# A change to a kernel

A Trainium2 kernel in Tile. Each change is traced through the code before it is run; then its result is given, and at the end why.

## The inputs

The reference program's inputs, by name, type and shape:

~~~text
x: float32 [64, 32, 256]
ctx_1024: float32 [64, 257, 256]
mask_BxS2_bk0: bool [64, 257]
L0_xattn_rms_scale: float32 [256]
L0_xattn_q_w: float32 [4, 256, 64]
L0_xattn_kv_w: float32 [2, 1, 256, 64]
L0_xattn_out_w: float32 [4, 64, 256]
L0_attn_Wq: float32 [256, 256]
L0_attn_Wk: float32 [256, 256]
L0_attn_Wv: float32 [256, 256]
L0_attn_Wo: float32 [256, 256]
L0_attn_qn_w: float32 [16]
L0_attn_kn_w: float32 [16]
L0_ffn_Wg: float32 [256, 8]
L0_ffn_W1: float32 [8, 256, 512]
L0_ffn_W2: float32 [8, 512, 256]
L1_xattn_Wq_c: float32 [256, 256]
L1_xattn_bq_c: float32 [256]
L1_xattn_Wk_s: float32 [256, 256]
L1_xattn_bk_s: float32 [256]
L1_xattn_Wv_s: float32 [256, 256]
L1_xattn_bv_s: float32 [256]
L1_xattn_Wq_s: float32 [256, 256]
L1_xattn_bq_s: float32 [256]
L1_xattn_Wk_c: float32 [256, 256]
L1_xattn_bk_c: float32 [256]
L1_xattn_Wv_c: float32 [256, 256]
L1_xattn_bv_c: float32 [256]
L1_xattn_Wg: float32 [256, 512]
L1_xattn_bg: float32 [256]
L1_attn_Q_w: float32 [16, 256, 64]
L1_attn_Q_b: float32 [16, 64]
L1_attn_K_w: float32 [16, 256, 64]
L1_attn_K_b: float32 [16, 64]
L1_attn_V_w: float32 [16, 256, 64]
L1_attn_V_b: float32 [16, 64]
L1_attn_O_w: float32 [16, 64, 256]
L1_attn_O_b: float32 [256]
L1_ffn_Wr: float32 [256, 8]
L1_ffn_br: float32 [8]
L1_ffn_W_up: float32 [4, 256, 682]
L1_ffn_b_up: float32 [4, 682]
L1_ffn_W_down: float32 [8, 682, 256]
L1_ffn_b_down: float32 [8, 256]
L2_xattn_tab_g: float32 [256]
L2_xattn_tab_b: float32 [256]
L2_xattn_vid_g: float32 [256]
L2_xattn_vid_b: float32 [256]
L2_xattn_Wq: float32 [256, 768]
L2_xattn_Wk: float32 [256, 768]
L2_xattn_Wv: float32 [256, 768]
L2_xattn_q_g: float32 [768]
L2_xattn_q_b: float32 [768]
L2_xattn_k_g: float32 [768]
L2_xattn_k_b: float32 [768]
L2_xattn_Wo: float32 [768, 256]
L2_xattn_bo: float32 [256]
L2_attn_norm_g: float32 [256]
L2_attn_norm_b: float32 [256]
L2_attn_Wq: float32 [256, 1024]
L2_attn_Wkv: float32 [256, 2048]
L2_attn_q_scale: float32 [64]
L2_attn_k_scale: float32 [64]
L2_attn_null_kv: float32 [16, 4, 64]
L2_attn_Wout: float32 [1024, 256]
L2_ffn_w1_w: float32 [1024, 256]
L2_ffn_w1_s: float32 [1024]
L2_ffn_w2_w: float32 [1024, 256]
L2_ffn_w2_s: float32 [1024]
L2_ffn_h1_w: float32 [1024, 1024]
L2_ffn_h1_s: float32 [1024]
L2_ffn_h2_w: float32 [1024, 1024]
L2_ffn_h2_s: float32 [1024]
L2_ffn_w3_w: float32 [256, 1024]
L2_ffn_w3_s: float32 [256]
L3_xattn_Wq: float32 [256, 256]
L3_xattn_bq: float32 [256]
L3_xattn_Wk: float32 [256, 256]
L3_xattn_bk: float32 [256]
L3_xattn_Wv: float32 [256, 256]
L3_xattn_bv: float32 [256]
L3_xattn_Wo: float32 [256, 256]
L3_xattn_bo: float32 [256]
L3_attn_Wq: float32 [1024, 256]
L3_attn_Wk: float32 [1024, 256]
L3_attn_Wv: float32 [1024, 256]
L3_attn_Wo: float32 [256, 1024]
L3_attn_bo: float32 [256]
L3_ffn_packed_weight: int32 [16384]
L3_ffn_weight_scale: float32 [1]
L3_ffn_bias: float32 [256]
~~~

## The kernel

This version passes the check below. Parts that the changes do not touch are left out, as marked.

~~~python
import math
from contextlib import ExitStack, contextmanager
import numpy as np
import concourse.bass as bass
import concourse.tile as tile
from concourse import mybir
from concourse.masks import make_identity
F32 = mybir.dt.float32
I32 = mybir.dt.int32
U8 = mybir.dt.uint8
U32 = mybir.dt.uint32
AF = mybir.ActivationFunctionType
# ... lines 13 to 15 left out
B, T, S, D = 64, 32, 257, 256
NT = B * T // 128
# ... lines 18 to 23 left out
LN_EPS = 1e-5
# ... lines 25 to 29 left out
SLOTS = 23
RSQRT_SEED = 0x5F3759DF
N_SLOTS = 7
# ... lines 33 to 132 left out
def _routing():
    k, n = np.arange(128)[:, None], np.arange(128)[None, :]
    before = (k < n).astype(np.float32)
    tiles = ((n > k) & ((n - k) % 8 == 0)).astype(np.float32)
# ... lines 137 to 139 left out
    slot = np.broadcast_to(np.arange(SLOTS, dtype=np.float32), (128, SLOTS))
# ... lines 141 to 143 left out
def _host(i):
# ... lines 145 to 149 left out
    lo, hi, _ = _interp()
# ... lines 151 to 233 left out
def skewed(bodies):
    waiting = [g if isinstance(g, tuple) else (k, g) for k, g in enumerate(bodies)]
    waiting.sort(key=lambda g: g[0])
    step = waiting[0][0]
    live = []
    while waiting or live:
        while waiting and waiting[0][0] == step:
            live.append(waiting.pop(0)[1])
        live = [g for g in live if next(g, "end") != "end"]
        step += 1
class Perceiver:
    def __init__(self, ctx, tc, a):
# ... lines 246 to 249 left out
        self.wpool = ctx.enter_context(tc.tile_pool(name="weights", bufs=N_SLOTS))
# ... lines 251 to 260 left out
        self.ctx_st = self.sb(self.const, [128, 2 * B, 6], "ctx_st")
        self.ctx_st_x = self.sb(self.const, [B, 1, 6], "ctx_st_x")
        self.k_wT = self.sb(self.const, [128, 6, D], "k_wT")
# ... lines 264 to 266 left out
        dram = ctx.enter_context(tc.tile_pool(name="rows_d", bufs=1, space=bass.MemoryType.DRAM))
# ... lines 268 to 274 left out
    def as_written(self, *engines):
        nc = self.nc
        block = nc.cur_bb
        first = block.bb.instructions[-1]
        yield
        assert nc.cur_bb is block
        traced = block.bb.instructions
        start = next(k for k in reversed(range(len(traced))) if traced[k] is first) + 1
        engines = [e.engine for e in engines]
        last = {}
        for ins in traced[start:]:
            if ins.engine not in engines:
                continue
            if ins.engine in last:
                self.tc.add_manual_dep(
                    ins,
                    last[ins.engine].name,
                    mybir.DependencyInfo(mybir.DependencyClass.NoSync, mybir.DependencyReason.DATA),
                    reason="as_written",
                )
            last[ins.engine] = ins
    def sb(self, pool, shape, tag, dtype=F32, bufs=None):
        self.n_tiles += 1
        return pool.tile(shape, dtype, tag=tag, name=f"{tag}_{self.n_tiles}", bufs=bufs)
    def weight(self, src, k=None):
# ... lines 300 to 309 left out
    def col(self, name, c=0, n=1):
        at = COL[name][0] + c
        return self.cols[:, at : at + n]
    def table(self, name):
        at, n = CON[name]
# ... lines 315 to 331 left out
        for _ in range(4):
# ... lines 333 to 337 left out
    def normalized(self, pool, src, tag, eps=LN_EPS, out=None):
        nc = self.nc
        p, n = src.shape
        st = self.sb(pool, [p, 6], "ln_st")
        nc.vector.bn_stats(st, src)
        mv = self.sb(pool, [p, 2], "ln_mv")
        nc.vector.bn_aggr(mv, st)
        r = self.rsqrt(pool, mv[:, 1:2], eps, "ln_r")
        if out is None:
            out = self.sb(pool, [p, n], tag)
        nc.vector.tensor_scalar(out, src, mv[:, 0:1], r, ALU.subtract, ALU.mult)
        return out
    def transposed(self, ps, src, tag, n=2):
# ... lines 351 to 354 left out
    def mm(self, out, pairs):
        last = len(pairs) - 1
        for j, (l, r) in enumerate(pairs):
            self.nc.tensor.matmul(out, lhsT=l, rhs=r, start=j == 0, stop=j == last)
# ... lines 359 to 361 left out
    def layer_input(self, pool, ps, i, tag):
        n = self.normalized(pool, self.x[:, i, :], "n")
        pt = self.transposed(ps, n, tag)
        nT = self.sb(pool, [128, 2, 128], "nT")
# ... lines 366 to 370 left out
        src = self.a["ctx"][b]
# ... lines 372 to 380 left out
    def softmax_257(self, pool, src, scale=1.0, mx=None):
# ... lines 382 to 396 left out
    def keys_first(self, pool, ps, e, tag="pt"):
# ... lines 398 to 420 left out
    def mean_square(self, pool, st, tag):
        nc = self.nc
        p, n, _ = st.shape
# ... lines 424 to 433 left out
    def l0_xattn(self):
# ... lines 435 to 437 left out
        with ExitStack() as st:
            one = st.enter_context(tc.tile_pool(name="l0x_1", bufs=1))
            dram = st.enter_context(tc.tile_pool(name="l0x_d", bufs=1, space=bass.MemoryType.DRAM))
# ... lines 441 to 468 left out
            s1 = self.sb(one, [128, 2], "s1")
# ... lines 470 to 541 left out
            def queries(i):
# ... lines 543 to 558 left out
                nT = self.sb(pool, [128, 2, 128], "nT")
# ... lines 560 to 575 left out
            def context(n):
# ... lines 577 to 583 left out
                for c in range(2):
                    m = 2 * n + c
                    py = self.sb(ps, [128, D + 1 + 64], "y", bufs=3)
# ... lines 587 to 627 left out
                py = self.sb(ps, [128, D], "m", bufs=2)
# ... lines 629 to 636 left out
    def l0_attn(self):
# ... lines 638 to 640 left out
        with ExitStack() as st:
# ... lines 642 to 662 left out
            def turned(i):
                pt = self.sb(ps, [128, 2, 128], "m")
                self.transposed_into(pt, t_n[i], 2)
                nT = self.sb(pool, [128, 2, 128], "nT")
                nc.scalar.copy(nT, pt)
                t_nT[i] = nT
            def projected(i):
                nT, v = t_nT[i], vs[i % 4]
# ... lines 671 to 692 left out
            def heads_first(i):
# ... lines 694 to 697 left out
                for hh in range(2):
                    nc.scalar.activation(
# ... lines 700 to 702 left out
                        scale=kw[:, hh : hh + 1],
# ... lines 704 to 747 left out
            def output(i):
                py = self.sb(ps, [128, D], "o")
                self.mm(py, [(t_o[i][:, k, :], wo[:, k, :]) for k in range(4)])
                nc.vector.tensor_tensor(self.x[:, i, :], self.x[:, i, :], py, ALU.add)
# ... lines 752 to 772 left out
    def heads_softmax(self, pool, src, bd, scale, plus=0.0):
# ... lines 774 to 782 left out
        nc.scalar.activation(e, e, AF.Exp, scale=scale)
# ... lines 784 to 791 left out
    def routing_tables(self, one):
# ... lines 793 to 796 left out
        before = self.sb(one, [128, 264], "rt_before", BF16)
# ... lines 798 to 804 left out
        return dict(
# ... lines 806 to 810 left out
            slot=t[:, 328 : 328 + SLOTS],
# ... lines 812 to 814 left out
    def probabilities(self, one, pool, ps, wr, br, rows):
        nc = self.nc
        pl = self.sb(ps, [128, NT, 8], "l", bufs=1)
        for i in range(NT):
            self.normalized(pool, self.x[:, i, :], "n", out=rows[:, i, 0:D])
            pt = self.transposed(ps, rows[:, i, 0:D], "m")
            nT = self.sb(pool, [128, 2, 128], "nT")
# ... lines 822 to 852 left out
                [(tab["before"], masks[:, j].rearrange("p i e -> p (i e)")), (t, tab["tiles"])],
# ... lines 854 to 858 left out
        at = self.sb(pool, [128, 8], "pl_at", I32)
# ... lines 860 to 880 left out
        above = self.sb(one, [128, 8], "pl_above")
# ... lines 882 to 892 left out
    def l0_ffn(self):
        nc, tc, a = self.nc, self.tc, self.a
        wg = self.weight(a["l0f_wg"], 2)
        with ExitStack() as st:
            one = st.enter_context(tc.tile_pool(name="l0f_1", bufs=1))
            dram = st.enter_context(tc.tile_pool(name="l0f_d", bufs=1, space=bass.MemoryType.DRAM))
# ... lines 899 to 909 left out
            with tc.tile_pool(name="l0r", bufs=3) as pool:
# ... lines 911 to 938 left out
            at = self.sb(one, [128, NT, 8], "at")
# ... lines 940 to 948 left out
            with tc.tile_pool(name="l2r", bufs=1) as rows:
# ... lines 950 to 952 left out
            nc.vector.tensor_tensor(past, bcast(end[0:1], 1, SLOTS), bcast(tab["slot"][0:1], 2, 8), ALU.is_le)
# ... lines 954 to 960 left out
            w1 = w[:, :, 0:1024].rearrange("p e (k f) -> p e k f", k=2)
            w2 = w[:, :, 1024:2048].rearrange("p e (k f) -> p e k f", k=4)
            for s in range(SLOTS):
# ... lines 964 to 967 left out
                xT = self.sb(pool, [128, 2, 128], "nT")
# ... lines 969 to 976 left out
                py = self.sb(ps, [128, D], "y")
# ... lines 978 to 989 left out
    def l1_xattn(self):
# ... lines 991 to 996 left out
        with ExitStack() as st:
# ... lines 998 to 1003 left out
            def product(dst, u, v):
                for o in range(2):
                    pp = self.sb(ps, [128, D], "m")
                    self.mm(pp, [(u[:, k, o * 128 : (o + 1) * 128], v[:, k, :]) for k in range(2)])
                    nc.vector.tensor_copy(dst[:, o, :], pp)
# ... lines 1009 to 1021 left out
            A = self.sb(one, [128, 2, D], "A")
# ... lines 1023 to 1026 left out
            Bm = self.sb(one, [128, 2, D], "B")
# ... lines 1028 to 1046 left out
            def body(i):
# ... lines 1048 to 1074 left out
                n, nT = self.layer_input(pool, ps, i, "m")
# ... lines 1076 to 1082 left out
                pb = self.sb(ps, [128, 1], "m")
# ... lines 1084 to 1102 left out
                for side in range(2):
                    for k in range(2):
                        for b in range(NB):
                            q = slice(b * T, (b + 1) * T)
                            at = slice(side * 128 + b * T, side * 128 + (b + 1) * T)
                            nc.tensor.matmul(
                                ps2[q, side, :], lhsT=qs[:, k, at], rhs=nT[:, k, q], start=k == 0, stop=k == 1
# ... lines 1110 to 1113 left out
                nc.vector.tensor_tensor(m2, m2, sh, ALU.subtract)
                e2 = self.sb(pool, [128, 2, T], "e2")
                nc.vector.tensor_tensor(e2, ps2, bcast(m2, 2, T), ALU.subtract)
                nc.scalar.activation(e2, e2, AF.Exp, scale=1.0 / 16)
# ... lines 1118 to 1122 left out
                nc.scalar.copy(eT, pe)
                s2 = self.sb(pool, [128, 2], "s2")
                nc.vector.tensor_reduce(s2, e2, AX.X, ALU.add)
                nc.vector.reciprocal(s2, s2)
                nc.vector.tensor_tensor(s2, s2, wtab, ALU.mult)
                p2 = self.sb(pool, [128, T], "p2")
                nc.vector.tensor_scalar(p2, e2[:, 0, :], s2[:, 0:1], None, ALU.mult)
                nc.vector.scalar_tensor_tensor(p2, e2[:, 1, :], s2[:, 1:2], p2, ALU.mult, ALU.add)
                bd = bds[i % 2]
                for b in range(NB):
                    q = slice(b * T, (b + 1) * T)
                    nc.vector.transpose(bd[q, b, :], p2[q])
                pu = self.sb(ps, [128, D], "m")
                for c in range(2):
                    for b in range(NB):
                        q = slice(b * T, (b + 1) * T)
# ... lines 1139 to 1147 left out
                nc.scalar.copy(wT, pw)
# ... lines 1149 to 1151 left out
                nc.scalar.copy(uT, puT)
                py = self.sb(ps, [128, 2, D], "m")
                for k in range(2):
                    nc.tensor.matmul(
                        py.rearrange("p a n -> p (a n)"),
# ... lines 1157 to 1161 left out
                for k in range(2):
                    nc.tensor.matmul(py[:, 1, :], lhsT=wT[:, k, :], rhs=VC[:, k, 1, :], start=False, stop=k == 1)
# ... lines 1164 to 1166 left out
                nc.vector.tensor_tensor(z, py[:, 1, :], bg, ALU.add)
                nc.scalar.activation(z, z, AF.Tanh, scale=0.5)
                c2s = self.sb(pool, [128, D], "c2s")
                nc.vector.tensor_tensor(c2s, py[:, 0, :], bvs, ALU.add)
                s2c = self.sb(pool, [128, D], "s2c")
                nc.vector.tensor_tensor(s2c, pz, bvc, ALU.add)
                nc.gpsimd.tensor_tensor(c2s, c2s, s2c, ALU.subtract)
# ... lines 1174 to 1178 left out
    def attn64(self, name, w, biases, rows, masked, plus):
# ... lines 1180 to 1182 left out
        G = 2
        with ExitStack() as st:
# ... lines 1185 to 1189 left out
            NG = NT // G
            nTs, qks, vs, pos = {}, {}, {}, {}
            def rows_of(g):
                return [self.normalized(pool, self.x[:, G * g + j, :], f"n{j}") for j in range(G)]
            def turned(g, ns):
                nT = self.sb(pool, [128, 2, G * 128], "nTg")
                for j in range(G):
                    pt = self.transposed(ps, ns[j], "m")
                    nc.scalar.copy(nT[:, :, j * 128 : (j + 1) * 128], pt)
                nTs[g] = nT
            def projected(g, k):
                wt = (wq, wk)[k]
                t = self.sb(pool, [128, 8, G * 128], "qk"[k])
                for c in range(8):
                    pp = self.sb(ps, [128, G * 128], "m")
                    self.mm(pp, [(wt[:, kk, c * 128 : (c + 1) * 128], nTs[g][:, kk, :]) for kk in range(2)])
                    if biases:
                        nc.scalar.activation(t[:, c, :], pp, AF.Identity, bias=self.col(biases[k], c))
                    else:
                        nc.scalar.copy(t[:, c, :], pp)
                qks[g, k] = t
            def value_rows(g, j):
                v = self.sb(pool, [128, 1024], "v", bufs=4)
                for hf in range(2):
                    pv = self.sb(ps, [128, 512], "m")
                    f = slice(hf * 512, (hf + 1) * 512)
                    self.mm(pv, [(nTs[g][:, k, j * 128 : (j + 1) * 128], wv[:, k, f]) for k in range(2)])
                    nc.scalar.copy(v[:, f], pv)
                vs[g, j] = v
            def scores(g, j):
                qT, kT = qks[g, 0], qks[g, 1]
                psc = self.sb(ps, [128, 2, 512], "s", bufs=1)
                for c in range(8):
                    for b in range(NB):
                        q = slice(b * T, (b + 1) * T)
                        at = slice(j * 128 + b * T, j * 128 + (b + 1) * T)
                        for hh in range(2):
                            r = slice(64 * hh, 64 * hh + 64)
# ... lines 1228 to 1240 left out
            def weighted(g, j):
                v, bd = vs[g, j], bds[j]
                po = self.sb(ps, [128, 8, 128], "o", bufs=1)
                for h in range(16):
                    r = slice(64 * (h % 2), 64 * (h % 2) + 64)
# ... lines 1246 to 1249 left out
                if biases:
                    nc.vector.tensor_tensor(oT, po, bcast(self.col(biases[2], 0, 8), 2, 128), ALU.add)
                else:
                    nc.scalar.copy(oT, po)
                pos[g, j] = oT
            def output(g, j):
                i, oT = G * g + j, pos[g, j]
                py = self.sb(ps, [128, D], "m")
                self.mm(py, [(oT[:, c, :], wo[:, c, :]) for c in range(8)])
                xi = self.x[:, i, :]
                nc.gpsimd.tensor_tensor(xi, xi, bo, ALU.add)
                nc.vector.tensor_tensor(xi, xi, py, ALU.add)
            turned(0, rows_of(0))
            projected(0, 0)
            ns = rows_of(1)
# ... lines 1265 to 1267 left out
            turned(1, ns)
            for g in range(NG):
                more = g + 1 < NG
                scores(g, 0)
                if more:
                    projected(g + 1, 0)
                scores(g, 1)
                if g + 2 < NG:
                    ns = rows_of(g + 2)
                if more:
                    projected(g + 1, 1)
                weighted(g, 0)
                if more:
                    value_rows(g + 1, 0)
                output(g, 0)
                weighted(g, 1)
                if more:
                    value_rows(g + 1, 1)
                if g + 2 < NG:
                    turned(g + 2, ns)
                output(g, 1)
# ... lines 1289 to 1292 left out
    def l1_ffn(self):
# ... lines 1294 to 1297 left out
        with ExitStack() as st:
            one = st.enter_context(tc.tile_pool(name="l1f_1", bufs=1))
            dram = st.enter_context(tc.tile_pool(name="l1f_d", bufs=1, space=bass.MemoryType.DRAM))
# ... lines 1301 to 1309 left out
            sums = self.sb(dram, [NT * 128, D], "sums")
            nc.scalar.dma_start(sums.rearrange("(i p) f -> p i f", p=128), self.x)
# ... lines 1312 to 1336 left out
            for e in range(8):
                if e % 2 == 0:
                    up = self.weight(a["l1f_up"][e // 2], 2)
                t = self.sb(self.wpool, [128, 2048], "w")
# ... lines 1341 to 1345 left out
                for hf in range(2):
# ... lines 1347 to 1351 left out
                    nc.scalar.copy(xT[:, :, hf * 128 : (hf + 1) * 128], pt)
                    gs.append(g)
                mT = self.sb(pool, [128, 6, 256], "mT", bufs=2)
                for c, m in FC:
                    ph = self.sb(ps, [128, 256], "h")
                    self.mm(ph[:m], [(up[:, k, c * 128 : c * 128 + m], xT[:, k, :]) for k in range(2)])
                    nc.scalar.activation(
                        mT[:m, c, :], ph[:m], AF.Silu, bias=self.col("L1_ffn_b_up", 6 * (e // 2) + c)[:m]
                    )
                for hf in range(2):
                    py = self.sb(ps, [128, D], "y")
                    self.mm(
                        py,
# ... lines 1365 to 1368 left out
                    nc.vector.tensor_scalar(y, py, gs[hf][:, D + e : D + e + 1], None, ALU.mult)
                    nc.gpsimd.indirect_dma_start(
                        sums,
# ... lines 1372 to 1376 left out
            for i in range(NT):
                nc.sync.dma_start(self.x[:, i, :], sums[i * 128 : (i + 1) * 128, :])
    def l2_keys_map(self, one, ps, wk):
        nc = self.nc
        g, bt = self.col("L2_xattn_tab_g", 0, 2), self.col("L2_xattn_tab_b", 0, 2)
# ... lines 1382 to 1384 left out
        for k in range(2):
            nc.vector.tensor_scalar(wk[:, k, :], wk[:, k, :], mean[:, k : k + 1], None, ALU.subtract)
        gb = self.sb(one, [128, 2], "k_gb")
        nc.vector.tensor_tensor(gb, g, bt, ALU.subtract)
        nc.vector.tensor_scalar(gb, gb, 1.0 / D, None, ALU.mult)
        wt = self.sb(one, [128, 2, 768], "k_w")
        for hf in range(2):
            f = slice(hf * 384, (hf + 1) * 384)
            pr = self.sb(ps, [128, 384], "m", bufs=2)
            self.mm(pr, [(gb[:, k : k + 1].to_broadcast([128, 128]), wk[:, k, f]) for k in range(2)])
            for k in range(2):
                nc.vector.scalar_tensor_tensor(
                    wt[:, k, f], wk[:, k, f], g[:, k : k + 1], pr, ALU.mult, ALU.subtract
                )
        yield
        wT = self.k_wT
        for c in range(6):
# ... lines 1402 to 1406 left out
            nc.scalar.copy(wT[:, c, :], pt)
        yield
        q = self.sb(one, [128, 2, D], "k_q")
        for k in range(2):
            pq = self.sb(ps, [128, D], "m", bufs=2)
            self.mm(pq, [(wT[:, c, k * 128 : (k + 1) * 128], wT[:, c, :]) for c in range(6)])
            nc.scalar.copy(q[:, k, :], pq)
# ... lines 1414 to 1423 left out
        nc.vector.tensor_scalar(mr, mr, tot, None, ALU.subtract)
        for k in range(2):
            nc.vector.scalar_tensor_tensor(
                qm[:, k, 0:D], q[:, k, :], mr[:, k : k + 1], pc, ALU.subtract, ALU.subtract
# ... lines 1428 to 1432 left out
    def l2_row_scales(self, one, st, qa, qb, tot, tag):
# ... lines 1434 to 1436 left out
        sb = lambda t: self.sb(one, [p, n], tag + t)
# ... lines 1438 to 1440 left out
        v.tensor_tensor(d, st[:, :, 1], st[:, :, 4], ALU.subtract)
# ... lines 1442 to 1453 left out
        ab = self.sb(one, [p, 2, n], tag + "ab")
        v.tensor_tensor(ab[:, 0, :], rk, rc, ALU.mult)
        v.tensor_tensor(d, ab[:, 0, :], m, ALU.mult)
        v.tensor_tensor(ab[:, 1, :], rk, d, ALU.subtract)
        return m, rc, ab
    def l2_rows(self, one, ps):
# ... lines 1460 to 1464 left out
        m_, rc_, ab = self.l2_row_scales(one, self.ctx_st, self.k_qa, self.k_qb, self.k_tot, "s_")
        nc.vector.tensor_copy(self.c_mean.rearrange("p b c -> p (b c)"), m_)
        nc.vector.tensor_copy(self.c_rc.rearrange("p b c -> p (b c)"), rc_)
        pa = self.sb(ps, [B, 2, 2, 128], "m")
        t = self.sb(one, [128, 2, 2, B], "r_abc")
        nc.vector.tensor_copy(t, ab.rearrange("p j (b c) -> p c j b", c=2))
        for j in range(2):
            for c in range(2):
                nc.tensor.transpose(pa[:, c, j, :], t[:, c, j, :], self.ident)
        abT = self.sb(one, [B, 2, 2, 128], "r_abT")
        nc.scalar.copy(abT, pa)
# ... lines 1476 to 1486 left out
        nc.vector.tensor_scalar(xr, xr, xm, xrc, ALU.subtract, ALU.mult)
# ... lines 1488 to 1491 left out
    def l2_xattn(self):
# ... lines 1493 to 1496 left out
        with ExitStack() as st:
            one = st.enter_context(tc.tile_pool(name="l2x_1", bufs=1))
            dram = st.enter_context(tc.tile_pool(name="l2x_d", bufs=1, space=bass.MemoryType.DRAM))
            abd, mean, rc, nxT, wT = self.abd, self.c_mean, self.c_rc, self.nxT, self.k_wT
# ... lines 1501 to 1505 left out
            for j, n in enumerate(("q_g", "q_b")):
                nc.vector.scalar_tensor_tensor(
                    qg[:, 6 * j : 6 * j + 6],
                    self.col("L2_xattn_" + n, 0, 6),
                    0.125,
                    self.col("L2_xattn_k_g", 0, 6),
# ... lines 1512 to 1517 left out
            with ExitStack() as st1:
# ... lines 1519 to 1533 left out
                pb = self.sb(ps, [128, 6], "m")
                for f in range(6):
                    self.mm(
                        pb[:, f : f + 1],
                        [
                            (wv[:, k, f * 128 : (f + 1) * 128], self.col("L2_xattn_tab_b", k))
# ... lines 1540 to 1542 left out
                nc.vector.tensor_copy(bvp, pb)
                for k in range(2):
                    nc.vector.tensor_scalar(
                        wv[:, k, :], wv[:, k, :], self.col("L2_xattn_tab_g", k), None, ALU.mult
# ... lines 1547 to 1551 left out
            t_n, t_q, t_u, t_o, t_c, t_s, t_p = ({} for _ in range(7))
            def row_values():
# ... lines 1554 to 1557 left out
                nc.scalar.copy(vx, pv)
                for hs in range(0, 12, 2):
                    t = self.sb(pool, [B, 2, D], "nv", bufs=1)
                    for h in range(hs, hs + 2):
                        r = slice(64 * (h % 2), 64 * (h % 2) + 64)
                        pn = self.sb(ps, [B, D], "m")
                        self.mm(pn, [(vx[r, h // 2, :], wo[r, h // 2, :])])
                        if h % 2:
                            nc.scalar.copy(t[:, h - hs, :], pn)
                        else:
                            nc.vector.tensor_copy(t[:, h - hs, :], pn)
                    nc.sync.dma_start(nvd[:, hs : hs + 2, :], t)
# ... lines 1570 to 1573 left out
            def scaled(out, src, mr):
                nc.vector.tensor_scalar(out, src, mr[0][:, 0:1], mr[1], ALU.subtract, ALU.mult)
# ... lines 1576 to 1589 left out
            def turned(i):
                pt = self.transposed(ps, t_n[i], "m")
                nT = self.sb(pool, [128, 2, 128], "nT")
                for k in range(2):
                    nc.scalar.activation(
                        nT[:, k, :],
                        pt[:, k, :],
                        AF.Identity,
                        bias=self.col("L2_xattn_vid_b", k),
                        scale=self.col("L2_xattn_vid_g", k),
                    )
                t_n[i] = nT
            def projected(i):
                pqs = []
                bs = self.sb(pool, [128, 2, 6], "w_bs")
                for hf in range(2):
                    pq = self.sb(ps, [128, 384], "m")
                    f = slice(hf * 384, (hf + 1) * 384)
                    self.mm(pq, [(t_n[i][:, k, :], wq[:, k, f]) for k in range(2)])
                    nc.vector.bn_stats(bs[:, hf, :], pq)
                    pqs.append(pq)
# ... lines 1611 to 1634 left out
            def heads_first(i):
                q = t_q[i][0]
                q2 = self.sb(pool, [128, 6, 128], "q2", bufs=1)
                for tr in range(2):
                    pqT = self.transposed(ps, q[:, tr * 384 : (tr + 1) * 384], "m", 3)
                    for ff in range(3):
                        f = 3 * tr + ff
                        nc.scalar.activation(
# ... lines 1643 to 1646 left out
                            scale=qg[:, f : f + 1],
                        )
                t_q[i] = q2
            def folded(i):
                q2 = t_q[i]
                ut = self.sb(pool, [128, 2, NB, 12, T], "ut")
                for tr in range(2):
                    for k in range(2):
                        pus = [self.sb(ps, [128, 3, 128], "m") for _ in range(2)]
                        for ff in range(3):
                            f = 3 * tr + ff
                            for hh in range(2):
                                r = slice(64 * hh, 64 * hh + 64)
# ... lines 1660 to 1663 left out
                        for hh in range(2):
                            dst = ut[:, k, :, 6 * tr + hh : 6 * tr + 6 : 2, :].rearrange("p b h t -> p h b t")
                            src = pus[hh].rearrange("p h (b t) -> p h b t", b=NB)
                            if hh:
                                nc.scalar.copy(dst, src)
                            else:
                                nc.vector.tensor_copy(dst, src)
# ... lines 1671 to 1693 left out
            def output(i):
                py = self.sb(ps, [128, D], "m")
                self.mm(
                    py, [(es[i % 2], nvs[i % 2])] + [(t_o[i][:, f, :], wo[:, f, :]) for f in range(6)]
                )
                xi = self.x[:, i, :]
                nc.gpsimd.tensor_tensor(xi, xi, bo, ALU.add)
                nc.vector.tensor_tensor(xi, xi, py, ALU.add)
            def loaded(b):
# ... lines 1703 to 1706 left out
                ab = self.sb(pool, [128, 2, S], "ab", bufs=3)
                nc.sync.dma_start(ab, abd[b : b + 1].to_broadcast([128, 2, S]))
                t_c[b] = ct, cT, ab
            def rows_scaled(b):
                ct, cT, ab = t_c[b]
                nc.gpsimd.tensor_tensor(cT, cT, bcast(ab[:, 0, :], 1, 2), ALU.mult)
                nc.gpsimd.tensor_tensor(cT, cT, bcast(ab[:, 1, :], 1, 2), ALU.add)
# ... lines 1714 to 1717 left out
            def scores(b):
# ... lines 1719 to 1723 left out
                for g in range(3):
# ... lines 1725 to 1733 left out
                    pss.append(psc)
                bi = self.sb(pool, [128, 3], "bi")
                nc.vector.tensor_tensor(bi, nm, zz[:, bl, :], ALU.subtract)
# ... lines 1737 to 1749 left out
            def rows_first(b):
# ... lines 1751 to 1754 left out
                for c in range(P2):
# ... lines 1756 to 1758 left out
                    if c:
                        nc.scalar.copy(pT[:, c], pp)
# ... lines 1761 to 1763 left out
                if bl == NB - 1:
# ... lines 1765 to 1767 left out
                    nc.scalar.copy(e, pe)
# ... lines 1769 to 1774 left out
            def sums(b):
                i, bl = b // NB, b % NB
                uo, cn, pT = t_u[i][1], t_c[b][1], t_p[b]
                for k in range(2):
# ... lines 1779 to 1788 left out
                    else:
                        nc.scalar.copy(uo[:, k, :, bl, :], pu)
            def tile_steps(n):
                return [
# ... lines 1793 to 1798 left out
                    (turned, n + 3),
# ... lines 1800 to 1802 left out
                    (output, n - 9),
                ]
            st.enter_context(self.as_written(nc.tensor, nc.vector, nc.scalar))
            for n in range(-6, B + 7):
                steps = [(loaded, n + 1), (scores, n - 2), (sums, n - 4)]
# ... lines 1808 to 1818 left out
    def l2_attn(self):
# ... lines 1820 to 1822 left out
        with ExitStack() as st:
# ... lines 1824 to 1828 left out
            nc.vector.tensor_scalar(qs, self.col("L2_attn_q_scale"), 8.0, None, ALU.mult)
            ks = self.col("L2_attn_k_scale")
# ... lines 1831 to 1851 left out
            for j in range(3):
                t = self.sb(one, [128, 8, NB, 2 + T], f"kT{j}")
                for b in range(NB):
                    for hh in range(2):
                        q = slice(64 * hh, 64 * hh + 64)
                        nc.vector.tensor_scalar(t[q, :, b, 0:2], pn[q, :, hh, :], ks[q], None, ALU.mult)
                kTs.append(t)
# ... lines 1859 to 1867 left out
            for c in range(8):
                for hh in range(2):
                    q = slice(64 * hh, 64 * hh + 64)
# ... lines 1871 to 1879 left out
            t_n, t_nT, t_qk, t_T, t_v, t_p, t_o = ({} for _ in range(7))
# ... lines 1881 to 1886 left out
            def scaled(src, mr, tag):
                mv, r = mr
                out = self.sb(pool, [128, D], tag)
                nc.vector.tensor_scalar(out, src, mv[:, 0:1], r, ALU.subtract, ALU.mult)
# ... lines 1891 to 1899 left out
            def turned(i):
                n, n2 = t_n[i]
                pt = self.transposed(ps, n, "m")
                nT = self.sb(pool, [128, 2, 128], "nT")
                nc.scalar.copy(nT, pt)
                pt = self.transposed(ps, n2, "m")
                n2T = self.sb(pool, [128, 2, 128], "n2T")
                for k in range(2):
                    nc.scalar.activation(
                        n2T[:, k, :],
                        pt[:, k, :],
                        AF.Identity,
                        bias=self.col("L2_attn_norm_b", k),
                        scale=self.col("L2_attn_norm_g", k),
                    )
                t_nT[i] = n2T, nT
            def projected(i, k):
# ... lines 1917 to 1919 left out
                for hf in range(2):
                    f = slice(hf * 512, (hf + 1) * 512)
# ... lines 1922 to 1933 left out
            def heads_first(i, k):
                pT = self.transposed_into(self.sb(ps, [128, 8, 128], "b"), t_qk[i, k], 8)
                if k:
                    t = kTs[i % 3]
                    nc.scalar.activation(
                        t[:, :, :, 2:K], pT.rearrange("p c (b t) -> p c b t", b=NB), AF.Copy, scale=ks
                    )
                else:
                    t = self.sb(pool, [128, 8, 128], "q")
                    nc.scalar.activation(t, pT, AF.Copy, scale=qs)
                t_T[i, k] = t
            def value_rows(i):
                v = self.sb(pool, [128, 1024], "v", bufs=3)
                for hf in range(2):
                    pv = self.sb(ps, [128, 512], "m")
                    f = slice(hf * 512, (hf + 1) * 512)
                    self.mm(pv, [(t_nT[i][1][:, k, :], wv[:, k, f]) for k in range(2)])
                    nc.scalar.copy(v[:, f], pv)
                t_v[i] = v
            def scores(i):
                qT, kT = t_T[i, 0], t_T[i, 1]
                psc = self.sb(ps, [128, 2, 512], "c", bufs=1)
                for c in range(8):
                    for b in range(NB):
                        q = slice(b * T, (b + 1) * T)
                        for hh in range(2):
                            r = slice(64 * hh, 64 * hh + 64)
# ... lines 1961 to 1970 left out
            def exponentials(i):
# ... lines 1972 to 1974 left out
                nc.vector.tensor_tensor(s, s, bcast(mx, 2, K), ALU.subtract)
# ... lines 1976 to 1986 left out
            def weighted(i):
# ... lines 1988 to 1991 left out
                nc.scalar.copy(p0T[:32], pp0)
                po = self.sb(ps, [128, 8, 128], "c", bufs=1)
                for h in range(16):
                    r = slice(64 * (h % 2), 64 * (h % 2) + 64)
# ... lines 1996 to 1999 left out
                nc.scalar.copy(oT, po)
                t_o[i] = oT, p0T
            def output(i):
                oT, p0T = t_o[i]
                py = self.sb(ps, [128, D], "m")
                self.mm(py, [(p0T, nvo)] + [(oT[:, c, :], wo[:, c, :]) for c in range(8)])
                nc.vector.tensor_tensor(self.x[:, i, :], self.x[:, i, :], py, ALU.add)
            norm_1(0), norm_2(0), norm_3(0), turned(0)
            st.enter_context(self.as_written(nc.tensor, nc.vector, nc.scalar, nc.gpsimd))
            for i in range(NT + 2):
                steps = [
                    (i - 2, diagonal),
                    (i, lambda t: projected(t, 0)),
                    (i + 1, norm_1),
                    (i, lambda t: lengths(t, 0)),
                    (i - 2, weighted),
                    (i + 1, norm_2),
                    (i, lambda t: projected(t, 1)),
                    (i, lambda t: unit(t, 0)),
                    (i + 1, norm_3),
                    (i - 1, scores),
                    (i, lambda t: lengths(t, 1)),
                    (i - 1, exponentials),
                    (i - 2, output),
                    (i, lambda t: unit(t, 1)),
                    (i - 1, divided),
                    (i, value_rows),
                    (i, lambda t: heads_first(t, 0)),
                    (i + 1, turned),
                    (i, lambda t: heads_first(t, 1)),
                ]
                for t, step in steps:
                    if 0 <= t < NT and not (t == 0 and step in (norm_1, norm_2, norm_3, turned)):
                        step(t)
    def transposed_into(self, out, src, n):
        for c in range(n):
            self.nc.tensor.transpose(out[:, c, :], src[:, c * 128 : (c + 1) * 128], self.ident)
# ... lines 2037 to 2042 stand in the diff
        with ExitStack() as st:
            one = st.enter_context(tc.tile_pool(name="l2f_1", bufs=1))
            h2 = []
            for q in range(4):
                t = self.sb(one, [128, 8, 256], f"h2_{q}")
                nc.sync.dma_start(t, a["l2f_h2"][q].rearrange("p (k n) -> p k n", k=8))
# ... lines 2049 to 2091 stand in the diff
        wo = self.weight(a["l3x_wo"], 4)
        with ExitStack() as st:
            one = st.enter_context(tc.tile_pool(name="l3x_1", bufs=1))
            dram = st.enter_context(tc.tile_pool(name="l3x_d", bufs=1, space=bass.MemoryType.DRAM))
            pool = st.enter_context(tc.tile_pool(name="l3x", bufs=3))
            ps = st.enter_context(tc.tile_pool(name="l3x_p", bufs=2, space=PSUM))
            bo = self.row(one, "L3_xattn_bo")
            bv = self.sb(one, [64, 4], "bv")
            nc.sync.dma_start(bv, a["l3x_bv"])
            oTs = self.zeroed(one, [128, 4, NB, T], "oT")
            half = self.sb(one, [128, 2], "half")
            nc.vector.tensor_scalar(half, self.table("pair"), 0.25, None, ALU.mult)
            xT = self.sb(one, [128, 2, B], "xT")
            nc.sync.dma_start(xT, a["ctxXT"].rearrange("p (k b) -> p k b", k=2))
            vd = self.sb(dram, [4, B, 4, 16], "vd")
            pv = self.sb(ps, [B, D], "m")
            self.mm(pv, [(xT[:, k, :], wv[:, k, :]) for k in range(2)])
            vx = self.sb(one, [B, D], "vx")
            nc.vector.tensor_copy(vx, pv)
            for j in range(4):
                nc.sync.dma_start(vd[j], vx.rearrange("b (r j d) -> j b r d", r=4, j=4)[j])
            tiles = {}
            def start(i):
                _, nT = self.layer_input(pool, ps, i, "m")
                pq = self.sb(ps, [128, 2, 128], "m")
                for o in range(2):
                    self.mm(pq[:, o, :], [(wq[:, k, o * 128 : (o + 1) * 128], nT[:, k, :]) for k in range(2)])
                q = self.sb(pool, [128, 2, 128], "q")
                for o in range(2):
                    nc.scalar.activation(q[:, o, :], pq[:, o, :], AF.Identity, bias=self.col("L3_xattn_bq", o))
                qb = self.sb(pool, [128, 2, NB, 2, T], "qb")
                for c in range(2):
                    nc.gpsimd.tensor_tensor(
                        qb[:, c],
# ... lines 2126 to 2137 left out
            def finish(i):
# ... lines 2139 to 2148 left out
                py = self.sb(ps, [128, D], "m")
                self.mm(py, [(oT[:, h].rearrange("p b t -> p (b t)"), wo[:, h, :]) for h in range(4)])
                xi = self.x[:, i, :]
                nc.gpsimd.tensor_tensor(xi, xi, bo, ALU.add)
                nc.vector.tensor_tensor(xi, xi, py, ALU.add)
            def body(b):
# ... lines 2155 to 2161 left out
                for o in range(2):
                    pk = self.sb(ps, [128, S], "m")
                    self.mm(pk, [(wk[:, k, o * 128 : (o + 1) * 128], cT[:, k, :]) for k in range(2)])
                    nc.scalar.activation(kT[:, o, :], pk, AF.Identity, bias=self.col("L3_xattn_bk", o))
# ... lines 2166 to 2172 left out
                pss = [self.sb(ps, [128, S], "s", bufs=4) for _ in range(4)]
                for c in range(2):
                    for r in range(4):
                        f = slice(32 * r, 32 * r + 32)
# ... lines 2177 to 2194 left out
                for c in range(2):
# ... lines 2196 to 2198 left out
                    if c:
                        nc.scalar.copy(eT[:, c], pe)
# ... lines 2201 to 2209 left out
                for j in range(4):
                    q = slice(j * T, (j + 1) * T)
# ... lines 2212 to 2218 left out
    def l3_ffn(self):
        nc, tc, a = self.nc, self.tc, self.a
        with ExitStack() as st:
# ... lines 2222 to 2230 left out
            for q in range(4):
                u = self.sb(pool, [128, 2, 64], "u", I32)
                nc.vector.tensor_scalar(u, pk, 2 * q, 3, ALU.logical_shift_right, ALU.bitwise_and)
                nc.vector.tensor_scalar(w[:, :, q, :], u, 1.0, ws, ALU.subtract, ALU.mult)
            w = w.rearrange("p k q r -> p k (q r)")
            for i in range(NT):
                n = self.normalized(pool, self.x[:, i, :], "n")
# ... lines 2238 to 2247 left out
                nc.vector.tensor_scalar(t, t, MAGIC, 127.0, ALU.subtract, ALU.min)
# ... lines 2249 to 2251 left out
                nc.scalar.copy(tT, pt)
                py = self.sb(ps, [128, D], "y")
                self.mm(py, [(tT[:, k, :], w[:, k, :]) for k in range(2)])
# ... lines 2255 to 2257 left out
                nc.vector.tensor_tensor(y, xi, py, ALU.add)
# ... lines 2259 to 2273 left out
def perceiver(tc, a):
    with ExitStack() as ctx:
        p = Perceiver(ctx, tc, a)
        with tc.tile_pool(name="forms", bufs=1) as pool:
# ... lines 2278 to 2296 left out
~~~

## The check

Each version is built for the chip and then run in the instruction-level simulator with its race detector on. The run must end, and the outputs must be finite and agree with the reference within bounds. A version can fail by a data race, a semaphore race, a deadlock, NaN or inf, wrong values, a read of memory that it has not written, or a refusal by the build. The simulator fills memory that was never written with NaN and refuses most reads of bytes that still belong to an earlier tile. Tile gives a tile its slot at its first write; tiles of one tag take their slots in the order in which the code first writes them, while other ready work may be reordered; a deadlock over slots is found when the kernel is built. The race detector takes semaphore waits and drains, with what follows from them, as order. Queue order serves between TensorE's matmuls and transposes, except in the row-tile case below; on another engine it does not order a compute instruction's write after an earlier compute instruction's read, whatever the distance. It also counts as data races, when nothing orders them, two engines on one PSUM bank and 32-partition quadrant, reads included; two matmuls from different row tiles of one tiling mode into one bank and quadrant; and two Pool instructions in which different Q7 cores both read or both write the same 16 partitions, the cores being counted from each operand's start partition. A wait on an engine's compute instruction covers its earlier compute instructions. Most reads of SBUF or PSUM bytes last written under another tensor's name are refused, padding included.

## Change 1, to the kernel above

~~~diff
--- before.py
+++ after.py
@@ -2037,6 +2037,7 @@
         return out
     def l2_ffn(self):
         nc, tc, a = self.nc, self.tc, self.a
+        NG, TG = 8, 256
         w1 = self.weight(a["l2f_w1"], 2)
         w2 = self.weight(a["l2f_w2"], 2)
         h1 = [self.weight(a["l2f_h1"][q], 8) for q in range(4)]
@@ -2049,43 +2050,130 @@
                 h2.append(t)
             w3 = self.sb(one, [128, 8, 256], "w3")
             nc.sync.dma_start(w3, a["l2f_w3"].rearrange("p (k n) -> p k n", k=8))
-            hs = (h1, h2)
             pool = st.enter_context(tc.tile_pool(name="l2f", bufs=2))
             ps = st.enter_context(tc.tile_pool(name="l2f_p", bufs=2, space=PSUM))
             s3 = self.row(one, "L2_ffn_w3_s")
-            for g in range(4):
-                nT = self.sb(pool, [128, 2, 512], "nTg")
-                for j in range(4):
-                    n = self.normalized(pool, self.x[:, 4 * g + j, :], "n")
+            slot = self.sb(self.wpool, [128, 2048], "w").rearrange("p (j k n) -> p j k n", j=2, k=4)
+            spare = [slot[:, 0], slot[:, 1], self.k_wT[:, 0:4, :]]
+            u_st = self.ctx_st.rearrange("p b s -> p (b s)")
+            us = [
+                [self.sb(one, [128, 2, 128], f"u{j}") for j in range(2)],
+                [u_st[:, 256 * j : 256 * j + 256].rearrange("p (m t) -> p m t", m=2) for j in range(2)],
+            ]
+            def combined(w, name, eng):
+                out = []
+                for q in range(2):
+                    top, low = w[q], w[2 + q]
+                    a11, a12, a21, a22 = top[:, 0:4], top[:, 4:8], low[:, 0:4], low[:, 4:8]
+                    s1, s2, s4 = (spare.pop() if spare else self.sb(one, [128, 4, 256], f"{name}_{q}{j}") for j in range(3))
+                    eng.tensor_tensor(s2, a21, a22, ALU.add)
+                    eng.tensor_copy(s1, s2)
+                    eng.tensor_tensor(s2, s2, a11, ALU.subtract)
+                    eng.tensor_tensor(a21, a11, a21, ALU.subtract)
+                    eng.tensor_tensor(s4, a12, s2, ALU.subtract)
+                    out.append((a11, a12, s4, a22, s1, s2, a21))
+                return out
+            hA, hB, hC, nTs, ns = {}, {}, {}, {}, {}
+            def turned(g):
+                nT = self.sb(pool, [128, 2, TG], "nTg", bufs=1)
+                for j in range(TG // 128):
+                    n = self.normalized(pool, self.x[:, TG // 128 * g + j, :], "n", out=self.sb(pool, [128, D], "n", bufs=1))
                     pt = self.transposed(ps, n, "m")
                     nc.scalar.copy(nT[:, :, j * 128 : (j + 1) * 128], pt)
-                h = self.sb(pool, [128, 8, 512], "h")
+                nTs[g] = nT
+            def halves(h, tag):
+                b11, b12 = h[:, 0:4, 0:128], h[:, 0:4, 128:256]
+                b21, b22 = h[:, 4:8, 0:128], h[:, 4:8, 128:256]
+                t1, t2, t4 = (self.sb(pool, [128, 4, 128], f"{tag}{j}", bufs=1) for j in range(3))
+                nc.gpsimd.tensor_tensor(t1, b12, b11, ALU.subtract)
+                nc.gpsimd.tensor_tensor(t2, b22, t1, ALU.subtract)
+                nc.gpsimd.tensor_tensor(b12, b22, b12, ALU.subtract)
+                nc.gpsimd.tensor_tensor(t4, b21, t2, ALU.subtract)
+                return b11, b21, b22, t4, t1, t2, b12
+            def gated(g):
+                h = self.sb(pool, [128, 8, TG], "hA", bufs=1)
                 for c in range(8):
                     o = slice(c * 128, (c + 1) * 128)
-                    pa = self.sb(ps, [128, 512], "h")
-                    self.mm(pa, [(w1[:, k, o], nT[:, k, :]) for k in range(2)])
-                    pb = self.sb(ps, [128, 512], "h2")
-                    self.mm(pb, [(w2[:, k, o], nT[:, k, :]) for k in range(2)])
-                    t = self.sb(pool, [128, 512], "t")
+                    pab = self.sb(ps, [128, 2, TG], "ab")
+                    pa, pb = pab[:, 0], pab[:, 1]
+                    self.mm(pa, [(w1[:, k, o], nTs[g][:, k, :]) for k in range(2)])
+                    self.mm(pb, [(w2[:, k, o], nTs[g][:, k, :]) for k in range(2)])
+                    t = self.sb(pool, [128, TG], "t")
                     nc.scalar.activation(t, pa, AF.Silu, scale=self.col("L2_ffn_w1_s", c))
                     nc.vector.scalar_tensor_tensor(
                         h[:, c, :], pb, self.col("L2_ffn_w2_s", c), t, ALU.mult, ALU.mult
                     )
-                for w, name in zip(hs, ("L2_ffn_h1_s", "L2_ffn_h2_s")):
-                    h2 = self.sb(pool, [128, 8, 512], "h")
-                    for c in range(8):
-                        o = slice((c % 2) * 128, (c % 2) * 128 + 128)
-                        pa = self.sb(ps, [128, 512], "h")
-                        self.mm(pa, [(w[c // 2][:, k, o], h[:, k, :]) for k in range(8)])
-                        nc.scalar.activation(h2[:, c, :], pa, AF.Gelu, scale=self.col(name, c))
-                    h = h2
-                for j in range(4):
-                    i = 4 * g + j
+                hA[g] = halves(h, "tA")
+            def hidden(A, B, name, tag):
+                out = self.sb(pool, [128, 8, TG], tag, bufs=1)
+                for q in range(2):
+                    xy = self.sb(ps, [128, 2, 2, 128], "xy")
+                    zv = self.sb(ps, [128, 2, 2, 128], "zv")
+                    x, y, z, v = xy[:, 0], xy[:, 1], zv[:, 0], zv[:, 1]
+                    def product(dst, n, more=False):
+                        for m in range(2):
+                            for k in range(4):
+                                nc.tensor.matmul(
+                                    dst[:, m, :],
+                                    lhsT=A[q][n][:, k, m * 128 : (m + 1) * 128],
+                                    rhs=B[n][:, k, :],
+                                    start=k == 0 and not more,
+                                    stop=k == 3,
+                                )
+                    def done(src, low, right):
+                        for m in range(2):
+                            c = 4 * low + 2 * q + m
+                            nc.scalar.activation(
+                                out[:, c, 128 * right : 128 * right + 128],
+                                src[:, m, :],
+                                AF.Gelu,
+                                scale=self.col(name, c),
+                            )
+                    u2, u3 = us[q]
+                    product(x, 0)
+                    product(y, 5)
+                    nc.scalar.copy(u3, x)
+                    nc.vector.tensor_tensor(u2, u3, y, ALU.add)
+                    product(z, 6)
+                    nc.vector.tensor_tensor(u3, u2, z, ALU.add)
+                    product(v, 4)
+                    nc.vector.tensor_tensor(u3, u3, v, ALU.add)
+                    done(u3, 1, 1)
+                    product(x, 1, more=True)
+                    done(x, 0, 0)
+                    product(z, 3, more=True)
+                    nc.vector.tensor_tensor(z, u2, z, ALU.add)
+                    done(z, 1, 0)
+                    product(v, 2, more=True)
+                    nc.vector.tensor_tensor(v, u2, v, ALU.add)
+                    done(v, 0, 1)
+                return out
+            def output(g):
+                h = hC[g]
+                for j in range(TG // 128):
+                    i = TG // 128 * g + j
                     py = self.sb(ps, [128, D], "m")
                     self.mm(py, [(h[:, k, j * 128 : (j + 1) * 128], w3[:, k, :]) for k in range(8)])
-                    y = self.sb(pool, [128, D], "y")
-                    nc.vector.tensor_tensor(y, py, s3, ALU.mult)
-                    nc.gpsimd.tensor_tensor(self.x[:, i, :], self.x[:, i, :], y, ALU.add)
+                    nc.vector.tensor_tensor(py, py, s3, ALU.mult)
+                    nc.vector.tensor_tensor(self.x[:, i, :], self.x[:, i, :], py, ALU.add)
+            st.enter_context(self.as_written(nc.tensor, nc.vector, nc.scalar))
+            turned(0)
+            A1 = A2 = None
+            for g in range(-1, NG + 1):
+                if g + 2 < NG:
+                    turned(g + 2) if g >= 0 else turned(1)
+                if 0 <= g - 1 < NG:
+                    hC[g - 1] = hidden(A2, hB[g - 1], "L2_ffn_h2_s", "hC")
+                if 0 <= g < NG:
+                    hB[g] = halves(hidden(A1, hA[g], "L2_ffn_h1_s", "hB"), "tB")
+                if g + 1 < NG:
+                    gated(g + 1)
+                if g == -1:
+                    A1 = combined(h1, "h1s", nc.vector)
+                if g == 0:
+                    A2 = combined(h2, "h2s", nc.gpsimd)
+                if 0 <= g - 1 < NG:
+                    output(g - 1)
     def l3_xattn(self):
         nc, tc, a = self.nc, self.tc, self.a
         wq, wk, wv = (self.weight(a["l3x_w"][j], 2) for j in range(3))
~~~

### Trace

1. The diff in order.
 - `NG, TG = 8, 256`: the FFN goes from four groups of 512 rows to eight of 256.
 - `hs` goes. A seventh "w" tile becomes `slot`, and `spare` holds its halves plus `k_wT[:, 0:4, :]`. `us` has two new tiles and two views of `ctx_st`.
 - `combined`: sums of weight blocks on DVE or Pool, `a21` overwritten in place.
 - `turned`: "nTg" becomes [128, 2, 256] with `bufs=1`; "n" gets `bufs=1`.
 - `halves`: Pool sums, tags "tA0..2"/"tB0..2", `b12` in place.
 - `gated`: PSUM tag "ab", SBUF "hA" and "t".
 - `hidden`: PSUM tags "xy" and "zv", `product` with `more`, results to "hB"/"hC".
 - `output`: DVE scales `py` in PSUM and adds to x.
 - The loop runs g = -1..8 under `as_written(nc.tensor, nc.vector, nc.scalar)`.

2. Is the algebra right? The A tuple is (a11, a12, s4, a22, s1, s2, a21 as a11-a21), the B tuple (b11, b21, b22, b21-t2, t1, t2, b22-b12). u2 = P0+P5. The (1,1) block is u2+P6+P4, (0,0) is P0+P1, (1,0) is u2+P6+P3, and (0,1) is u2+P4+P2. These are the seven-product identities with the sign of t4 folded in. In `combined`, a21 is read by s2 before it is overwritten; in `halves`, t1 reads b12 first. `c = 4 * low + 2 * q + m` matches `w[q]` and `w[2 + q]`. As algebra it holds.

3. Space and legality. PSUM: "m", "ab", "xy", "zv", two slots each, none above 2 KiB, so 8 banks exactly. The 512 floats used in `ctx_st` fit its 768 (2·64·6), and `k_wT` has six blocks of 256, so 0:4 exists. SBUF: `pool` shrinks from about 48 to 41 KiB, and `one` grows by nine 4 KiB tiles and two 1 KiB tiles. The constants are left out, so the total cannot be formed. Pool touches only SBUF here, and the DVE sums have at most one PSUM input: `u2` and `u3` are SBUF, `s3` is a row in `one`. These operands are legal.

4. New names before first read. `slot` and `k_wT` halves are written by `eng.tensor_tensor(s2, ...)`, `tensor_copy(s1, ...)` and the s4 line before any matmul. For q=0 of h1 the pops give s1=`k_wT`, s2=`slot[:,1]`, s4=`slot[:,0]`. u3 is written by `nc.scalar.copy(u3, x)`, u2 by the following add. The `ctx_st` views keep their tensor's name.

5. Slots with `bufs=1` on the h side. At trip g, `hidden(A2, hB[g-1])` reads the old hB before `hidden(A1, hA[g])` writes the new one, and `gated(g+1)` writes hA after that. hC of g-1 is read by `output(g-1)` in the same trip. Each of these has its last reader written before the next first write.

6. Slot of "nTg", one buffer. Before the loop, `turned(0)` writes nT0. At g=-1: `turned(g + 2) if g >= 0 else turned(1)`, so turned(1) runs; then `gated(g + 1)` is gated(0). The first write of nT1 is `nc.scalar.copy(nT[:, :, 0:128], pt)`, written before gated(0), whose matmuls read `nTs[0]`. With one slot, that copy needs nT0 released, and the release depends on all sixteen groups of gated(0) (8 c, w1 and w2).

7. Could the scheduler put gated(0) ahead of the copy? The TensorE side can progress: turned(1)'s transposes write "m" (two slots). turned(0) used both, and its ACT copies free them without needing nT1. Then gated(0) takes "ab" for c=0 and c=1. c=2 needs the slot of c=0, which is released only after `nc.scalar.activation(t, pa, AF.Silu, ...)` and the DVE product have read it.

8. Is that Silu free to run before the nT1 copy? Both are ACT instructions in the same block. `as_written` was entered before `turned(0)`, and on exit it chains every traced ACT instruction to the previous one by `add_manual_dep(ins, last[ins.engine].name, ...)`. nc.scalar is in its list, so the Silu of c=0 must follow turned(1)'s copies. The loop over `traced[start:]` leaves out none of them.

9. The cycle:
 - ACT copy of nT1 waits for the release of nT0.
 - The release waits for gated(0)'s matmuls at c=2..7.
 - c=2 waits for an "ab" slot.
 - That slot waits for the Silu of c=0.
 - The Silu waits, in ACT order, for the copy of nT1.

 Nothing outside supplies a second nTg slot: `bufs=1` is passed to `self.sb`, overriding the pool's 2. A middle trip repeats it: at g=3, turned(5) precedes gated(4), which still reads nT4. At g=7, g+2=9 and nothing is turned. The first trip already closes the cycle on every schedule.

10. The written bits. xy is one bank: x in columns 0..255, y in 256..511. `product(x, 0)` starts m=0, then m=1; `product(y, 5)` starts twice more. The Trainium skill's PSUM page says that a first-matmul flag clears the bits of the whole 2 KiB bank over the quadrants written, and that a later matmul without it overwrites where bits are clear. `product(x, 1, more=True)` has `start=False`, so its k=0 matmul overwrites P0 and the (0,0) block becomes P1 alone. z loses P6 likewise after `product(v, 4)`. v keeps P4 only for m=1, because the m=1 start cleared m=0. This is a second fault, giving wrong finite values if the kernel ran.

11. `output`: py is read and rewritten by DVE, then added to x by DVE. Tile orders these by the tile's accesses, and TensorE's next group in "m" waits for the release.

12. Weighing. The PSUM bits would give wrong values in execution, but the nTg cycle is met earlier, when slots are allotted at build, and it holds on every schedule. An SBUF overflow cannot be decided from the printed lines. The forecast is a deadlock over the single "nTg" slot, with turned(1) written ahead of gated(0) under enforced ACT order.

Verdict before the run: it deadlocks (chance of passing: 3 in 100).

### Result

The version deadlocked.

~~~text
DeadlockException: Deadlock detected!
Tile nTg_6853_24912 (needed by I-24926, InstTensorCopy from kernel.py::2082) is waiting for a slot of tag 'nTg' of pool 'l2f' (bufs=1); all of that tag's slots are held by nTg_6840_24883.
Tile ab_6871_24958 (needed by I-24959, InstMatmult from kernel.py::358) is waiting for a slot of tag 'ab' of pool 'l2f_p' (bufs=2); all of that tag's slots are held by ab_6867_24942, ab_6869_24950.
If the tiles on a line above must be live at the same time, raise bufs= for their tag or give some of them another tag.
  line 2381, in kernel: with tile.TileContext(nc) as tc:
~~~

## Trying a fix

Step 9 found it: nTg_6853 is turned(1)'s tile, blocked at its copy (line 2082) by nT0 in nTg_6840; ab_6871 is gated(0)'s third "ab" tile, behind ab_6867 and ab_6869. A repair can write gated(g + 1) first, without more space. Step 10's cleared bits also need mending.

~~~diff
--- before.py
+++ after.py
@@ -2118,5 +2118,5 @@
                                     lhsT=A[q][n][:, k, m * 128 : (m + 1) * 128],
                                     rhs=B[n][:, k, :],
-                                    start=k == 0 and not more,
+                                    start=n in (0, 6) and m == 0 and k == 0,
                                     stop=k == 3,
                                 )
@@ -2161,6 +2161,4 @@
             A1 = A2 = None
             for g in range(-1, NG + 1):
-                if g + 2 < NG:
-                    turned(g + 2) if g >= 0 else turned(1)
                 if 0 <= g - 1 < NG:
                     hC[g - 1] = hidden(A2, hB[g - 1], "L2_ffn_h2_s", "hC")
@@ -2169,4 +2167,6 @@
                 if g + 1 < NG:
                     gated(g + 1)
+                if g + 2 < NG:
+                    turned(g + 2)
                 if g == -1:
                     A1 = combined(h1, "h1s", nc.vector)
~~~

Each nTg tile is now first written after gated has read the previous one, so one slot serves. One start per bank, at m = 0 and k = 0 of products 0 and 6, clears the bits; every later column group overwrites once, then accumulates, so P0, P6 and P4 survive. No tile is added. The unprinted SBUF total and the rounding of the seven-product form against the bounds remain the risks. Chance of passing: 86 in 100.

The patched version stopped with an error in the simulator.

~~~text
RuntimeError: I-25033: start=False matmul into xy_6890_25027 outside an open accumulation group in that PSUM bank (none started, already stopped, or the data belongs to another group): missing start=True?
~~~

### A second try, on top of the first

The nTg deadlock is gone, and my-order-independent second fault shows: the start patch fell short. Counting from xy_6890_25027, I-25033 is likely product 0's first matmul for m = 1. Its start is now False, but stop=k == 3 has just closed the m = 0 group. By the message, keeping one start per bank with these matmuls as written would need one group held open across DVE and ACT reads. The more=True products have the same slip: their predecessors' groups are stopped as well. A repair has to give each column range its own started and stopped group, and keep P0, P6 and P4 outside TensorE's accumulation. u3 can hold P0 until product 1 is added, then u2 + P6; u2 can then take P4, after which products 3 and 2 need one addition each. No tile is needed, and all seven products stay.

~~~diff
--- before.py
+++ after.py
@@ -2111,5 +2111,5 @@
                     zv = self.sb(ps, [128, 2, 2, 128], "zv")
                     x, y, z, v = xy[:, 0], xy[:, 1], zv[:, 0], zv[:, 1]
-                    def product(dst, n, more=False):
+                    def product(dst, n):
                         for m in range(2):
                             for k in range(4):
@@ -2118,5 +2118,5 @@
                                     lhsT=A[q][n][:, k, m * 128 : (m + 1) * 128],
                                     rhs=B[n][:, k, :],
-                                    start=n in (0, 6) and m == 0 and k == 0,
+                                    start=k == 0,
                                     stop=k == 3,
                                 )
@@ -2135,15 +2135,17 @@
                     nc.scalar.copy(u3, x)
                     nc.vector.tensor_tensor(u2, u3, y, ALU.add)
+                    product(x, 1)
+                    nc.vector.tensor_tensor(x, u3, x, ALU.add)
+                    done(x, 0, 0)
                     product(z, 6)
                     nc.vector.tensor_tensor(u3, u2, z, ALU.add)
                     product(v, 4)
-                    nc.vector.tensor_tensor(u3, u3, v, ALU.add)
-                    done(u3, 1, 1)
-                    product(x, 1, more=True)
-                    done(x, 0, 0)
-                    product(z, 3, more=True)
-                    nc.vector.tensor_tensor(z, u2, z, ALU.add)
+                    nc.vector.tensor_tensor(u2, u2, v, ALU.add)
+                    nc.vector.tensor_tensor(v, u3, v, ALU.add)
+                    done(v, 1, 1)
+                    product(z, 3)
+                    nc.vector.tensor_tensor(z, u3, z, ALU.add)
                     done(z, 1, 0)
-                    product(v, 2, more=True)
+                    product(v, 2)
                     nc.vector.tensor_tensor(v, u2, v, ALU.add)
                     done(v, 0, 1)
~~~

Every product now starts and stops its own two groups, and no later matmul relies on their bits. The blocks are P0 + P1, u2 + P6 + P4, u2 + P6 + P3 and u2 + P4 + P2. Each DVE sum has one PSUM input, and Tile orders the accesses to xy and zv. No space or tile is added. What remains is the rounding against the bounds, and any fault after I-25033 that has not yet been reached. Chance of passing: 88 in 100.

The patched version passed the check.

The run confirms the new order and the self-contained product groups for the check; it was not run on a chip. "second fault shows" is false: the refused start=False came from the first try's own start line. "my-order-independent" has no basis. "A repair has to" says too much. The patch cures both faults. It gives up the early `turned(g + 2)` and the accumulation in PSUM, at seven DVE sums per q instead of five. No run tested the hunks of the second patch separately.

## Why change 1 failed

The deciding rule, from the code and the check's slot rule: a tile of a one-slot tag must not be first written, in an enforced engine order, ahead of work on that engine that the old tile's readers depend on. Before the change "nTg" took the pool's two slots, and each trip wrote all readers of its tile before the next trip's tile.

The second fault lies in `more=True`. By the Trainium skill's PSUM page, a start clears the bits of the whole bank over the written quadrants, and a later matmul without one overwrites where they are clear. The simulator asks more: by its message, a start=False matmul as written here needs an open group in the bank. Each predecessor of a `more=True` product had stopped its groups, so the patched version adds the products on DVE. Before the change, `self.mm` started and stopped each sum.

On a chip. The build stops while the instructions are being ordered, so no program exists and nothing reaches a chip.

The trace in hindsight. The forecast was right. Steps 6 to 9 decided it, and the message confirms both slot waits; the ACT link comes from the code. Step 3's SBUF total rests on left-out lines; the patched version fits with the same tiles.

Step 10's second fault was not run as written. Its rule of the bits holds for a chip, where the values would be wrong, but steps 10 and 12 take wrong values for the outcome of any execution. The first try's run shows that the simulator refuses a start=False matmul as written here outside an open group, so the `more=True` products would likely have been refused before any value was compared.

To carry over. When a change pins engines to written order and gives a tag one buffer, check that no reader of the old tile, and no instruction that those readers need for their own slots, comes to wait for the new tile's first write, through a slot or through the pinned order. Writing all of them before that first write is the plain way to be sure. When sums share a PSUM bank, check also which starts clear it and which stops close the group before a matmul without a start.
